# A change to a kernel

A Trainium2 kernel in raw Bass. Each change is traced through the code before it is run; then its result is given, and at the end why.

## The inputs

From the reference program:

~~~python
kernel_name = 'mk_conv_seq_d2_conv_nhwc256_r4_bc0e19'
~~~

The reference program's inputs, by name, type and shape:

~~~text
x: float32 [16, 56, 56, 64]
L0_conv_gamma: float32 [64]
L0_conv_beta: float32 [64]
L1_conv_n1_g: float32 [64]
L1_conv_n1_b: float32 [64]
L1_conv_n2_g: float32 [64]
L1_conv_n2_b: float32 [64]
L1_conv_w1: float32 [2, 8, 8, 8]
L1_conv_b1: float32 [2, 8, 8]
L1_conv_w2: float32 [2, 8, 8, 8]
L1_conv_b2: float32 [2, 8, 8]
L1_conv_mw1: float32 [64, 256]
L1_conv_mb1: float32 [256]
L1_conv_mw2: float32 [256, 64]
L1_conv_mb2: float32 [64]
~~~

## The kernel

This version passes the check below. Parts that the changes do not touch are left out, as marked.

~~~python
from contextlib import ExitStack
import numpy as np
import concourse.bass as bass
from concourse import mybir
F32 = mybir.dt.float32
F32R = mybir.dt.float32r
I32 = mybir.dt.int32
ALU = mybir.AluOpType
ACT = mybir.ActivationFunctionType
AX_X = mybir.AxisListType.X
B, H, W, C = 16, 56, 56, 64
N_TOK = B * H * W
NB = 8
BS = C // NB
HID = 4 * C
KF = H // 2 + 1
PAIRS = B // 2
ROWS = 2 * H
FREE = W * C
WP = W // 2
CH = C // 2
KR = 2 * KF
KHP = (KF + 1) // 2
SPEC = KF * KF
EPS_COV, EPS_LN, LAM = 1e-3, 1e-5, 0.01
HH = HID // 2
RSQRT_GUESS = 1597463007.0
SLICES = 7
SW = W // SLICES
S1, S2, L1, L2, INVW, TR, B_CHUNKS = 0, 8, 16, 24, 32, 40, 56
A_CHUNKS, C_CHUNKS = 14, 42
RING_A, RING_B, RING_C = 2, 4, 2
C_ACT, C_DVE = 28, 14
def first(i):
    return isinstance(i, int) and i == 0
def last_pair(i):
    return isinstance(i, int) and i == PAIRS - 1
def tr_at(k):
    return TR + k if k < 4 else TR + 4 + 2 * (k - 4)
def fin_at(k):
    return TR + 5 + 2 * k if k < 4 else TR + 8 + k
L1_DVE = (4, 6)
B_READERS = [("act",)] * B_CHUNKS
# ... lines 44 to 49 left out
def b_done(who, k):
    return sum(who in readers for readers in B_READERS[:k + 1])
B_ACT, B_DVE = (b_done(who, B_CHUNKS - 1) for who in ("act", "dve"))
X_BESIDE = {1: [[0], [], [1], []], 2: [[2], [], [3], []], 3: [[4], [5], [6], []]}
def lo_done(s):
    return 1 if s == 0 else 2 * s
def out_done(s):
    return C_DVE if s == SLICES - 1 else 2 * s + 3
def c_reader(k):
    if k == 0:
        return "dve", lo_done(0)
    s, j = (k - 1) // 6, (k - 1) % 6
    if j < 4:
        return "act", 4 * s + j + 1
    if j == 4 and s < SLICES - 1:
        return "dve", lo_done(s + 1)
    return "dve", out_done(s)
CONST_COLS = {"f1": 2 * KR, "f2": 4 * KF, "invw": 2 * 224, "invh": ROWS, "mask1": 128, "mask2": 128,
              "below": C, "minus": C, "ident": 128}
PARAM_COLS = {"w1": 256, "w2": 256, "mw1": HID, "mw2": 2 * 128, "beta": C, "g1": C, "b1": C, "mb2": C,
              "fb2": 256, "gamma": 1, "g2": 1, "b2": 1, "fb1": 2, "mb1": 2}
def offsets(cols):
    at, out = 0, {}
    for name, n in cols.items():
        out[name] = (at, at + n)
        at += n
    return out, at
def build(nc, x, consts, params, out):
# ... lines 78 to 81 left out
    with ExitStack() as ctx:
        def sb(name, shape, dtype=F32):
            return ctx.enter_context(nc.sbuf_tensor(name, shape, dtype))
        def sem(name):
            return ctx.enter_context(nc.semaphore(name))
        cst = sb("cst", [128, c_n])
        prm = sb("prm", [128, p_n])
        def cc(name, rows=128):
            return cst[0:rows, c_at[name][0]:c_at[name][1]]
        def pp(name, rows=128):
            return prm[0:rows, p_at[name][0]:p_at[name][1]]
        ident = cc("ident")
# ... lines 94 to 101 left out
        CW = 130
# ... lines 103 to 107 left out
        n2 = sb("n2", [ROWS, FREE])
        xT = sb("xT", [128, WP * ROWS])
        u_r = sb("u_r", [128, CH * 2 * KR])
        p_y = sb("p_y", [128, KHP * 256])
        o_g = sb("o_g", [128, FREE])
        n2T = sb("n2T", [128, 2, 4 * ROWS], F32R)
        hid = sb("hid", [HH, 2, 2, 4 * ROWS])
        oslice = sb("oslice", [ROWS, 2, SW * C])
        layer2 = sb("layer2", [2 * KR, L2_BUFS, 512])
        over = sb("over", [2 * KR, L2_BUFS, 512])
        under = sb("under", [2 * KR, L2_BUFS, 512])
        neg_lam = sb("neg_lam", [128, 1])
        stats = sb("stats", [ROWS, W, 6])
        small = sb("small", [ROWS, 10, W])
        psum = ctx.enter_context(nc.psum_tensor("psum", [128, 8, 512], F32))
# ... lines 123 to 145 left out
        DV_WEIGHTS = 7
        DV_MEAN = DV_WEIGHTS + 11
        DV_COV = DV_MEAN + 1
        DV_DIAG = DV_COV + 4 * (C - 1) - 1 + 3
        DV_W = DV_DIAG + 1 + 3 * 3 + 2
        DV_WY = DV_W + 2
        DV_ALL = DV_WY + 1
        PE_MEAN, PE_HB = 3, 4
        xbuf = [xin, ybuf, fbuf, n2]
        cent = [hbuf, rbuf]
        x_in, pe_a, pe_b, pe_c = sem("x_in"), sem("pe_a"), sem("pe_b"), sem("pe_c")
        a_act, a_dve = sem("a_act"), sem("a_dve")
        b_act, b_dve = sem("b_act"), sem("b_dve")
        c_act, c_dve = sem("c_act"), sem("c_dve")
        ln_step = [sem("ln1_step"), sem("ln2_step")]
        norm_step = [sem("norm1_step"), sem("norm2_step")]
        h0_step, h0_half = sem("h0_step"), sem("h0_half")
        shrunk, y_ready = sem("shrunk"), sem("y_ready")
        n1_ready, h_ready, r_ready = sem("n1_ready"), sem("h_ready"), sem("r_ready")
        n2_ready, f_biased, hi_ready = sem("n2_ready"), sem("f_biased"), sem("hi_ready")
        stored = [sem("stored0"), sem("stored1")]
        ring_a = [psum[:, j, :] for j in range(RING_A)]
        ring_b = [psum[:, RING_A + j, :] for j in range(RING_B)]
        ring_c = [psum[:, RING_A + RING_B + j, :] for j in range(RING_C)]
        u_v = u_r[0:ROWS, :].rearrange("p (m j) -> p m j", j=CH)
        r_v = u_r[:, 0:W * 64].rearrange("p (w m) -> p w m", m=64)
# ... lines 172 to 177 left out
        def quarter(q, cols):
            return slice(q * WP // 4 * cols, (q + 1) * WP // 4 * cols)
        def bc(ap2, n):
            return ap2.unsqueeze(2).broadcast_to((ROWS, n, C))
        def row(name, n):
            return pp(name, ROWS).unsqueeze(1).broadcast_to((ROWS, n, C))
        def layer_1_parts(k):
# ... lines 185 to 189 left out
        def turn_copy(copy, v, k):
            w0, n = TURN_WP[k]
            t = ring_b[tr_at(k) % RING_B][64 * v:64 * v + KR, 0:n * 128].rearrange("p (w b c) -> p b w c", b=2, c=C)
            g = o_g[:].rearrange("p (w v c) -> p w v c", v=2, c=C)
            for b in range(2):
                last = copy(g[C * b:C * b + KR, w0:w0 + n, v, :], t[:, b])
            return last
        with nc.Block() as block:
            @block.sync
            def _(sp):
                def load_for_covariance():
                    for q in range(4):
                        sp.dma_start(xin[:, quarter(q, 2 * C)], x_v[0][:, quarter(q, 2 * C)]).then_inc(s_first[q], 16)
                    for t in range(1, PAIRS):
                        if t >= 4:
                            sp.wait_ge(s_cent, t - 3)
                        sp.dma_start(xbuf[t % 4][:], x_v[t]).then_inc(s_x[t % 4], 16)
                        if t == 2:
                            sp.dma_start(cst[:], consts).then_inc(s_cst, 16)
                        if t == 3:
                            sp.dma_start(prm[:], params).then_inc(s_prm, 16)
                def load(p):
                    src = x_v[p] if isinstance(p, int) else x_v[bass.ds(p, 1)].rearrange("o p f -> (o p) f")
                    sp.dma_start(xin[:], src).then_inc(x_in, 16)
                def store(p, s):
                    sp.wait_ge(c_dve, p * C_DVE + out_done(s))
                    o = out_v[p] if isinstance(p, int) else out_v[bass.ds(p, 1)].rearrange("o p f -> (o p) f")
                    sp.dma_start(o[:, s * SW * C:(s + 1) * SW * C], oslice[:, s % 2, :]).then_inc(stored[s % 2], 16)
                load_for_covariance()
                sp.wait_ge(s_cent, PAIRS - 3)
                load(0)
                sp.wait_ge(pe_a, 7)
                load(1)
                sp.wait_ge(pe_a, A_CHUNKS + 7)
                load(2)
                with sp.Fori(1, PAIRS - 2) as i:
                    sp.wait_ge(pe_a, (i + 1) * A_CHUNKS + 7)
                    load(i + 2)
                    for s in range(SLICES):
                        store(i - 1, s)
                for p in range(PAIRS - 3, PAIRS):
                    for s in range(SLICES):
                        store(p, s)
                sp.wait_ge(stored[0], 16 * 4 * PAIRS)
                sp.wait_ge(stored[1], 16 * 3 * PAIRS)
            @block.gpsimd
            def _(pool):
                nc.gpsimd.memset(pilot_w[:], 1.0 / ROWS).then_inc(s_ones, 1)
                for t in cent:
                    nc.gpsimd.memset(t[:].rearrange("p (w k) -> p w k", k=CW)[:, :, 2 * C:CW], 1.0).then_inc(s_ones, 1)
                nc.gpsimd.memset(neg_lam[:], -LAM).then_inc(s_ones, 1)
                nc.gpsimd.memset(wy[:], 0.0).then_inc(s_ones, 1)
                nc.gpsimd.memset(o_g[:], 0.0).then_inc(s_ones, 1)
                nc.gpsimd.memset(u_r[:], 0.0).then_inc(s_ones, 1)
                h3, y3, r3, f3 = (t.rearrange("p (w c) -> p w c", c=C) for t in (h_nat, ybuf[:], r_nat, fbuf[:]))
                def bias_h(i):
                    for k in range(1 if first(i) else 2):
                        h = h3[:, k * WP:(k + 1) * WP]
                        pool.wait_ge(n1_ready, i * 2 + k + (1 if first(i) else 0))
                        nc.gpsimd.tensor_tensor(h, h, row("b1", WP), ALU.add).then_inc(h_ready, 1)
                def residual(i):
                    if not isinstance(i, int) or i > 0:
                        pool.wait_ge(b_dve, i * B_DVE)
                    pool.wait_ge(h_ready, i * 2 + 1)
                    nc.gpsimd.tensor_tensor(r3, h3, y3, ALU.add).then_inc(r_ready, 1)
                def bias_f(i):
                    if last_pair(i):
                        for k in range(2):
                            pool.wait_ge(n2_ready, 2 * i + k + 1)
                            f = f3[:, k * WP:(k + 1) * WP]
                            nc.gpsimd.tensor_tensor(f, f, row("mb2", WP), ALU.add).then_inc(f_biased, 1)
                    else:
                        pool.wait_ge(n2_ready, 2 * i + 2)
                        nc.gpsimd.tensor_tensor(f3, f3, row("mb2", W), ALU.add).then_inc(f_biased, 1)
                def shrunk_sum(i):
                    for c in range(8):
                        half, k = c // 4, c % 4
                        n = L2_KP[k] * 128
                        pool.wait_ge(shrunk, i * 8 + c + 1)
                        yk = y_v[0:2 * KR, 4 * k:4 * k + L2_KP[k], :].rearrange("p k (m h j) -> p h k m j", h=2, j=CH)[:, half]
                        a, b = (m[:, c % L2_BUFS, 0:n].rearrange("p (k m j) -> p k m j", m=4, j=CH) for m in (over, under))
                        nc.gpsimd.tensor_tensor(yk, a, b, ALU.subtract).then_inc(y_ready, 1)
                pool.wait_ge(s_prm, 16)
                bias_h(0)
                pool.wait_ge(h0_half, 1)
                residual(0)
                shrunk_sum(0)
                bias_h(1)
                with pool.Fori(1, PAIRS - 1) as i:
                    residual(i)
                    bias_f(i - 1)
                    shrunk_sum(i)
                    bias_h(i + 1)
                residual(PAIRS - 1)
                bias_f(PAIRS - 2)
                shrunk_sum(PAIRS - 1)
                bias_f(PAIRS - 1)
            @block.vector
            def _(dve):
                def rsqrt_newton(r, v, t, link):
                    link(nc.vector.tensor_scalar(r.bitcast(I32), v.bitcast(I32), -0.5, RSQRT_GUESS, ALU.mult, ALU.add))
                    for _ in range(3):
                        link(nc.vector.tensor_tensor(t, r, r, ALU.mult))
                        link(nc.vector.scalar_tensor_tensor(t, v, -0.5, t, ALU.mult, ALU.mult))
                        link(nc.vector.scalar_tensor_tensor(r, t, 1.5, r, ALU.add, ALU.mult))
                def covariance_and_factor():
                    count = [0]
                    def link(ins, wait=True):
                        ins.then_inc(s_dve, 1)
                        count[0] += 1
# ... lines 300 to 312 left out
                    def centre(t):
                        dve.wait_ge(s_x[t % 4], 16 * (t // 4) + (0 if t % 4 == 0 else 16))
                        if t >= 2:
                            dve.wait_ge(s_gram, t - 1)
                        centred(t, slice(0, WP * CW), slice(0, FREE)).then_inc(s_cent, 1)
                    for q in range(4):
                        if q > 0:
# ... lines 320 to 329 left out
                    link(nc.vector.tensor_scalar(mw1s[:], pp("mw1"), pp("g2"), None, ALU.mult))
# ... lines 331 to 387 left out
                LN_LINKS = 17
# ... lines 389 to 399 left out
                    def need(n):
                        dve.wait_ge(ln_step[ln], i * LN_LINKS + n + (LN_LINKS if half == 1 else 0))
# ... lines 402 to 415 left out
                def norm_count(i, ln, n):
                    return i * (4 if ln == 0 else 2) + n
                def half_w(t, k):
                    return t[:, k * WP * C:(k + 1) * WP * C].rearrange("p (w c) -> p w c", c=C)
                def subtract_mean(src, dst, ln, k):
                    nc.vector.tensor_tensor(half_w(dst, k), half_w(src, k), bc(small[:, 5 * ln, k * WP:(k + 1) * WP], WP),
                                            ALU.subtract).then_inc(norm_step[ln], 1)
# ... lines 423 to 432 left out
                def ln1_subtract(i, k):
                    subtract_mean(ybuf, h_nat, 0, k)
                def ln1_rstd(i, k):
                    multiply_rstd(h_nat, i, 0, k).then_inc(norm_step[0], 1)
                def ln1_gain(i, k):
                    dve.wait_ge(norm_step[0], norm_count(i, 0, 2 * k + 2))
                    return nc.vector.tensor_tensor(half_w(h_nat, k), half_w(h_nat, k), row("g1", WP), ALU.mult)
                def ln1_last(i, k):
                    ln1_gain(i, k).then_inc(n1_ready, 1)
                def ln2(i):
                    mean_rstd(i, 1)
                    for k in range(2):
                        subtract_mean(fbuf, n2, 1, k)
                        multiply_rstd(n2, i, 1, k).then_inc(n2_ready, 1)
                def ev_whiten(i, ks):
                    if not isinstance(i, int) or i > 0:
                        dve.wait_ge(r_ready, i)
                    for k in ks:
                        dve.wait_ge(pe_a, i * A_CHUNKS + 7 + k + 1)
                        nc.vector.tensor_tensor(
                            ybuf[:, k * 512:(k + 1) * 512].rearrange("p (w c) -> p w c", c=C),
                            ring_a[(k + 7) % RING_A][0:ROWS, :].rearrange("p (w c) -> p w c", c=C),
                            row("beta", 8), ALU.add).then_inc(a_dve, 1)
                def ev_layer_1(i):
                    for k in L1_DVE:
                        dve.wait_ge(pe_b, i * B_CHUNKS + L1 + k + 1)
                        for dst, src, bias in layer_1_parts(k):
                            last = nc.vector.tensor_scalar(dst, src, bias, 0.0, ALU.add, ALU.max)
                        last.then_inc(b_dve, 1)
                def ev_layer_2(i, half, ks):
                    for k in ks:
                        c = 4 * half + k
                        dve.wait_ge(pe_b, i * B_CHUNKS + L2 + c + 1)
                        if c >= L2_BUFS or not isinstance(i, int) or i > 0:
                            dve.wait_ge(shrunk, i * 8 + c - L2_BUFS + 1)
                        n = L2_KP[k] * 128
                        nc.vector.tensor_tensor(
                            layer2[:, c % L2_BUFS, 0:n].rearrange("p (k m) -> p k m", m=128),
                            ring_b[c % RING_B][0:2 * KR, 0:n].rearrange("p (k m) -> p k m", m=128),
                            pp("fb2", 2 * KR)[:, 128 * half:128 * half + 128].unsqueeze(1).broadcast_to((2 * KR, n // 128, 128)),
                            ALU.add).then_inc(b_dve, 1)
                def ev_rest(i, s):
                    k = 0 if s == 0 else 5 + 6 * (s - 1)
                    dve.wait_ge(pe_c, i * C_CHUNKS + k + 1)
                    for v in range(2):
                        dve.wait_ge(hi_ready, i * 2 * SLICES + 2 * s + v + 1)
                        last = nc.vector.tensor_tensor(n2T[C * (1 - v):C * (1 - v) + C, v, :],
                                                       ring_c[k % RING_C][C * v:C * v + C, 0:4 * ROWS],
                                                       n2T[C * v:C * v + C, v, :].bitcast(F32), ALU.subtract)
                    last.then_inc(c_dve, 1)
                def ev_mlp(i, s):
                    k = 6 + 6 * s if s < SLICES - 1 else C_CHUNKS - 1
                    dve.wait_ge(pe_c, i * C_CHUNKS + k + 1)
                    if s == 0:
                        dve.wait_ge(f_biased, i + 1)
                    if s == 3 and last_pair(i):
                        dve.wait_ge(f_biased, i + 2)
                    uses = 4 if s % 2 == 0 else 3
                    if s >= 2 or not isinstance(i, int) or i > 0:
                        dve.wait_ge(stored[s % 2], 16 * (i * uses + s // 2))
                    nc.vector.tensor_tensor(oslice[:, s % 2, :], ring_c[k % RING_C][0:ROWS, :],
                                            fbuf[:, s * SW * C:(s + 1) * SW * C], ALU.add).then_inc(c_dve, 1)
                def ev_turn(i, ks):
                    for k in ks:
                        dve.wait_ge(pe_b, i * B_CHUNKS + tr_at(k) + 1)
                        turn_copy(nc.vector.tensor_copy, 1, k).then_inc(b_dve, 1)
                def ev_inv_h(i, k):
                    if k == 0:
                        dve.wait_ge(r_ready, i + 1)
                    if k % 4 == 0 and not first(i):
                        dve.wait_ge(c_dve, (i - 1) * C_DVE + (out_done(3) if k == 0 else C_DVE))
                    at = fin_at(k)
                    dve.wait_ge(pe_b, i * B_CHUNKS + at + 1)
                    nc.vector.tensor_tensor(fbuf[:, k * 7 * C:(k + 1) * 7 * C], ring_b[at % RING_B][0:ROWS, 0:7 * C],
                                            r_nat[:, k * 7 * C:(k + 1) * 7 * C], ALU.add).then_inc(b_dve, 1)
                def ln2_stats(i, k):
                    dve.wait_ge(b_dve, i * B_DVE + b_done("dve", fin_at(k)))
                    last = stat_w(fbuf, range(7 * k, 7 * k + 7))
                    if k == 7 or k == 3 and last_pair(i):
                        last.then_inc(ln_step[1], 1)
                def step(i, ahead, behind):
                    def slice_(s, before, after):
                        before()
                        if behind and s < SLICES - 1:
                            ev_rest(i - 1, s + 1)
                        after()
                        if behind:
                            ev_mlp(i - 1, s)
                    def next_(what, *args):
                        if ahead:
                            what(i + 1, *args)
                    if behind:
                        for k in range(1, 8):
                            ln2_stats(i - 1, k)
                        ln2(i - 1)
                    next_(ev_whiten, [0, 1])
                    ev_layer_1(i)
                    if behind:
                        ev_rest(i - 1, 0)
                    slice_(0, lambda: next_(ev_whiten, [2, 3, 4, 5]), lambda: next_(ev_whiten, [6]))
                    slice_(1, lambda: (ev_layer_2(i, 0, [0, 1]), next_(ln1_stats, [0]), ev_layer_2(i, 0, [2])),
                           lambda: (ev_layer_2(i, 0, [3]), next_(ln1_stats, [1])))
                    slice_(2, lambda: (next_(ln1_stats, [2]), ev_layer_2(i, 1, [0]), next_(ln1_stats, [3]),
                                       ev_layer_2(i, 1, [1, 2])),
                           lambda: (ev_layer_2(i, 1, [3]), next_(ln1_stats, [4])))
                    slice_(3, lambda: (next_(ln1_stats, [5, 6, 7]), next_(mean_rstd, 0)), lambda: next_(ln1_subtract, 0))
                    slice_(4, lambda: (next_(ln1_rstd, 0), next_(ln1_last, 0)), lambda: next_(ln1_subtract, 1))
                    slice_(5, lambda: (next_(ln1_rstd, 1), ev_turn(i, [0, 1, 2])),
                           lambda: (ev_turn(i, [3]), next_(ln1_last, 1)))
                    def end_of_filter(ks):
                        for k in ks:
                            ev_turn(i, [4 + k])
                            ev_inv_h(i, k)
                            if not ahead and k > 0:
                                ln2_stats(i, k - 1)
                                if k == 3:
                                    ln2_stats(i, 3)
                    slice_(6, lambda: end_of_filter([0, 1, 2]), lambda: end_of_filter([3]))
                    if ahead:
                        ev_inv_h(i, 4)
                        ln2_stats(i, 0)
                        for k in range(5, 8):
                            ev_inv_h(i, k)
                def last_mlp(i):
                    mean_rstd(i, 1, 0)
                    subtract_mean(fbuf, n2, 1, 0)
                    multiply_rstd(n2, i, 1, 0).then_inc(n2_ready, 1)
                    ev_rest(i, 0)
                    for k in range(4, 8):
# ... lines 562 to 571 left out
                    subtract_mean(fbuf, n2, 1, 1)
                    multiply_rstd(n2, i, 1, 1).then_inc(n2_ready, 1)
                    ev_rest(i, 3)
                    ev_mlp(i, 2)
# ... lines 576 to 593 left out
                    nc.vector.tensor_tensor(half_w(h_nat, 1), half_w(h_nat, 1), row("b1", WP), ALU.add).then_inc(h0_half, 1)
# ... lines 595 to 602 left out
            def _(pe):
# ... lines 604 to 631 left out
                        last = nc.tensor.matmul(hb_ps[:, m:m + 1], pp("mw1", C)[:, HH * m:HH * m + HH], pp("b2", C),
                                                start=True, stop=True)
                    last.then_inc(s_pe, 1)
                def factor():
                    for k in range(C - 1):
                        j = max(k - 1, 0)
                        rows = elim[:, j % 2, k:k + C + 1]
                        pe.wait_ge(s_dve, DV_COV + 4 * j)
                        one = nc.tensor.matmul(rowk_ps[k % 2], ident[0:C, k:k + 1].broadcast_to((C, C)), rows,
                                               start=True, stop=(k == 0))
                        if k > 0:
                            pe.wait_ge(s_dve, DV_COV + 4 * j + 2)
                            one = nc.tensor.matmul(rowk_ps[k % 2], ahead_v[:, j % 2:j % 2 + 1].broadcast_to((C, C)),
                                                   rows, start=False, stop=True)
                        one.then_inc(s_pe, 1)
                        if k % 2 == 0 and 8 <= k < 8 + 2 * 7:
                            transpose_x(0, [(k - 8) // 2])
                    pe.wait_ge(s_dve, DV_W)
                    nc.tensor.transpose(wt_ps, ediag[:], ident[0:C, 0:C]).then_inc(s_pe, 1)
# ... lines 651 to 661 left out
                def free_c(i, k):
                    j = k - RING_C
                    if j < 0:
                        if isinstance(i, int) and i == 0:
                            return ring_c[k % RING_C]
                        who, n = c_reader(j + C_CHUNKS)
                        i = i - 1
                    else:
                        who, n = c_reader(j)
                    if who == "act":
                        pe.wait_ge(c_act, i * C_ACT + n)
                    else:
                        pe.wait_ge(c_dve, i * C_DVE + n)
                    return ring_c[k % RING_C]
# ... lines 676 to 741 left out
                def inv_w(i, ks):
                    for k in ks:
                        pe.wait_ge(y_ready, i * 8 + 4 + k // 2 + 1)
                        t = free_b(i, INVW + k)
                        for j in range(min(2, KHP - 2 * k)):
                            kp = 2 * k + j
                            n = min(2, KF - 2 * kp)
                            for r in range(2):
                                last = nc.tensor.matmul(t[:, j * 224:j * 224 + n * 112],
                                                        y_v[0:n * KR, kp, 128 * r:128 * r + 128],
                                                        inverse(r, n), start=(r == 0), stop=(r == 1))
                        last.then_inc(pe_b, 1)
                def turn(i, ks):
                    pe.wait_ge(b_act, i * B_ACT + b_done("act", TR - 1))
                    for k in ks:
                        t = free_b(i, tr_at(k))
                        w0, n = TURN_WP[k]
                        for j in range(n):
                            last = nc.tensor.transpose(t[:, j * 128:j * 128 + 128],
                                                       u_r[:, (w0 + j) * 128:(w0 + j + 1) * 128], ident)
                        last.then_inc(pe_b, 1)
                def inv_h(i, k):
                    pe.wait_ge(b_act, i * B_ACT + b_done("act", tr_at(k)))
                    pe.wait_ge(b_dve, i * B_DVE + b_done("dve", tr_at(k)))
                    t = free_b(i, fin_at(k))
                    nc.tensor.matmul(t[0:ROWS, 0:7 * C], cc("invh", GR), o_g[0:GR, k * 7 * C:(k + 1) * 7 * C],
                                     start=True, stop=True).then_inc(pe_b, 1)
                def transpose_n(i, s):
                    k = 0 if s == 0 else 5 + 6 * (s - 1)
                    if s == 0:
                        pe.wait_ge(n2_ready, 2 * i + 1)
                    if s == 3:
                        pe.wait_ge(n2_ready, 2 * i + 2)
                    t = free_c(i, k)
                    for j in range(4):
                        w = 4 * s + j
                        last = nc.tensor.transpose(t[:, j * ROWS:(j + 1) * ROWS], n2[:, w * 128:w * 128 + 128],
                                                   ident[0:ROWS, 0:ROWS])
                    last.then_inc(pe_c, 1)
                def mlp(i, s, fill):
                    pe.wait_ge(c_dve, i * C_DVE + lo_done(s))
                    for v in range(2):
                        for m in range(2):
                            if m == 1:
                                fill(v)
                            t = free_c(i, 1 + 6 * s + 2 * v + m)
                            for wt, p in ((mw1h, 0), (mw1l, 1)):
                                last = nc.tensor.matmul(t[:, 0:4 * ROWS], wt[:, HH * m:HH * m + HH], n2T[:, v, :],
                                                        start=(p == 0), stop=(p == 1))
                            last.then_inc(pe_c, 1)
                    fill(2)
                    if s < SLICES - 1:
                        transpose_n(i, s + 1)
                    fill(3)
                    k = 6 + 6 * s if s < SLICES - 1 else C_CHUNKS - 1
                    t = free_c(i, k)
                    pe.wait_ge(c_act, i * C_ACT + 4 * s + 4)
                    for w in range(SW):
                        at, zeros = (w * C, 32) if w < SW - 1 else (w * C - 32, 0)
                        for m in range(2):
                            last = nc.tensor.matmul(t[0:ROWS, at:at + 96],
                                                    hid[:, m, w % 2, (w // 2) * ROWS:(w // 2 + 1) * ROWS],
                                                    pp("mw2")[:, 128 * m + zeros:128 * m + zeros + 96],
                                                    start=(w == 0 and m == 0), stop=(w == SW - 1 and m == 1),
                                                    skip_group_check=True)
                    last.then_inc(pe_c, 1)
                def step(i, ahead, ahead2, behind):
                    def slice_(s, fill):
                        if behind:
                            mlp(i - 1, s, fill)
                        else:
                            for j in range(4):
                                fill(j)
                    def whiten_next(j):
                        if ahead and j < 3:
                            whiten(i + 1, [4 + j])
                    def and_x(s, what):
                        def both(j):
                            what(j)
                            if ahead2:
                                transpose_x(i + 2, X_BESIDE[s][j])
                        return both
                    dft_h(i)
                    if ahead:
                        whiten(i + 1, [0])
                    dft_w(i)
                    if ahead:
                        whiten(i + 1, [1])
                    layer_1(i)
                    if behind:
                        transpose_n(i - 1, 0)
                    if ahead:
                        whiten(i + 1, [2, 3])
                    slice_(0, whiten_next)
                    slice_(1, and_x(1, lambda j: layer_2(i, 0, j)))
                    slice_(2, and_x(2, lambda j: layer_2(i, 1, j)))
                    slice_(3, and_x(3, lambda j: inv_w(i, [j])))
                    slice_(4, lambda j: inv_w(i, [4 + j]))
                    slice_(5, lambda j: turn(i, [j]))
                    slice_(6, lambda j: (turn(i, [4 + j]), inv_h(i, j)))
                    for k in range(4, 8):
                        inv_h(i, k)
                covariance()
                factor()
                pe.wait_ge(s_dve, DV_WY)
                pe.wait_ge(s_ones, MEMSETS)
                whiten(0, range(7))
# ... lines 849 to 851 left out
                    step(i, True, True, True)
                step(PAIRS - 2, True, False, True)
                step(PAIRS - 1, False, False, True)
                transpose_n(PAIRS - 1, 0)
                for s in range(SLICES):
                    mlp(PAIRS - 1, s, lambda j: None)
            @block.scalar
            def _(act):
                def ev_x(i, ks):
                    for k in ks:
                        act.wait_ge(pe_a, i * A_CHUNKS + k + 1)
                        nc.scalar.activation(xT[:, k * 4 * ROWS:(k + 1) * 4 * ROWS], ring_a[k % RING_A][:, 0:4 * ROWS],
                                             ACT.Identity, bias=negm[:]).then_inc(a_act, 1)
                def ev_dft_h(i):
                    for k in range(8):
                        act.wait_ge(pe_b, i * B_CHUNKS + S1 + k + 1)
                        nc.scalar.copy(u_v[:, :, 4 * k:4 * k + 4],
                                       ring_b[k % RING_B][0:ROWS, 0:8 * KR].rearrange("p (j m) -> p m j", j=4)
                                       ).then_inc(b_act, 1)
                def ev_dft_w(i):
                    for k in range(8):
                        act.wait_ge(pe_b, i * B_CHUNKS + S2 + k + 1)
                        n = min(4, KF - 4 * k)
                        t = ring_b[k % RING_B][:, 0:n * 4 * KF].rearrange("p (k s h w) -> p s h k w", s=2, h=2, w=KF)
# ... lines 876 to 880 left out
                def ev_layer_1(i):
                    for k in range(8):
                        if k not in L1_DVE:
                            act.wait_ge(pe_b, i * B_CHUNKS + L1 + k + 1)
                            for dst, src, bias in layer_1_parts(k):
                                last = nc.scalar.activation(dst, src, ACT.Relu, bias=bias)
                            last.then_inc(b_act, 1)
                def ev_inv_w(i, ks):
                    for k in ks:
                        act.wait_ge(pe_b, i * B_CHUNKS + INVW + k + 1)
                        if k < 7:
                            src = ring_b[k % RING_B][:, 0:448].rearrange("p (j w m) -> p w j m", j=2, m=4)
# ... lines 893 to 896 left out
                        nc.scalar.copy(dst, src).then_inc(b_act, 1)
                def ev_turn(i, ks):
                    for k in ks:
                        act.wait_ge(pe_b, i * B_CHUNKS + tr_at(k) + 1)
                        turn_copy(nc.scalar.copy, 0, k).then_inc(b_act, 1)
                def ev_n2(i, s):
                    k = 0 if s == 0 else 5 + 6 * (s - 1)
                    act.wait_ge(pe_c, i * C_CHUNKS + k + 1)
                    for v in range(2):
                        nc.scalar.copy(n2T[C * v:C * v + C, v, :],
                                       ring_c[k % RING_C][C * v:C * v + C, 0:4 * ROWS]).then_inc(hi_ready, 1)
                def gelu(i, s, fill):
                    for q in range(4):
                        k = 1 + 6 * s + q
                        act.wait_ge(pe_c, i * C_CHUNKS + k + 1)
                        nc.scalar.activation(hid[:, q % 2, q // 2, :], ring_c[k % RING_C][:, 0:4 * ROWS], ACT.Gelu,
                                             bias=hbias[:, q % 2:q % 2 + 1]).then_inc(c_act, 1)
                        if q % 2 == 0:
                            fill(q // 2)
                    fill(2)
                    if s < SLICES - 1:
                        ev_n2(i, s + 1)
                    fill(3)
                def shrink(i, c):
                    n = L2_KP[c % 4] * 128
                    v = layer2[:, c % L2_BUFS, 0:n]
                    act.wait_ge(b_dve, i * B_DVE + b_done("dve", L2 + c))
                    if c >= L2_BUFS or not isinstance(i, int) or i > 0:
                        act.wait_ge(y_ready, i * 8 + c - L2_BUFS + 1)
                    nc.scalar.activation(over[:, c % L2_BUFS, 0:n], v, ACT.Relu, bias=neg_lam[0:2 * KR, :])
                    nc.scalar.activation(under[:, c % L2_BUFS, 0:n], v, ACT.Relu, bias=neg_lam[0:2 * KR, :],
                                         scale=-1.0).then_inc(shrunk, 1)
                def step(i, ahead2, behind):
                    def slice_(s, fill):
                        if behind:
                            gelu(i - 1, s, fill)
                        else:
                            for j in range(4):
                                fill(j)
                    def x_next(s, j):
                        if ahead2:
                            ev_x(i + 2, X_BESIDE[s][j])
                    def shrink_late(s, j):
                        x_next(s, j)
                        c = 4 * (s - 1) + j - 1
                        if c >= 0:
                            shrink(i, c)
                    def first_inv_w(j):
                        if j == 0:
                            shrink(i, 7)
                        ev_inv_w(i, [j])
                        x_next(3, j)
                    ev_dft_h(i)
                    ev_dft_w(i)
                    ev_layer_1(i)
                    if behind:
                        ev_n2(i - 1, 0)
                    slice_(0, lambda j: None)
                    slice_(1, lambda j: shrink_late(1, j))
                    slice_(2, lambda j: shrink_late(2, j))
                    slice_(3, first_inv_w)
                    slice_(4, lambda j: ev_inv_w(i, [4 + j]))
                    slice_(5, lambda j: ev_turn(i, [j]))
                    slice_(6, lambda j: ev_turn(i, [4 + j]))
# ... lines 961 to 974 left out
GR = C + KR
L2_KP = [4, 4, 4, KHP - 12]
L2_BUFS = 2
MEMSETS = 7
L1_PARTS = [(0, 15), (15, KF)]
TURN_WP = [(7 * (k // 2) + (0 if k % 2 == 0 else 4), 4 if k % 2 == 0 else 3) for k in range(8)]
def constants():
    at, n = offsets(CONST_COLS)
    c = np.zeros((128, n), np.float32)
    def put(name, m):
        c[:m.shape[0], at[name][0]:at[name][1]] = m.reshape(m.shape[0], -1)
# ... lines 986 to 1031 left out
def layout(i):
    at, n = offsets(PARAM_COLS)
    p = np.zeros((128, n), np.float32)
    def put(name, m):
        p[:m.shape[0], at[name][0]:at[name][1]] = m.reshape(m.shape[0], -1)
    def rows(v):
        return np.broadcast_to(v.reshape(1, -1), (128, v.size))
    G = CH // BS
    w1 = i["L1_conv_w1"].reshape(2, 2, G, BS, BS)
    w2 = i["L1_conv_w2"].reshape(2, 2, G, BS, BS)
# ... lines 1042 to 1049 left out
    for r in range(2):
        for ro in range(2):
            part = ro if r == 0 else 1 - ro
            a[:, r, :, :, :, ro] = w2[part].transpose(1, 2, 0, 3)[None, :, :, :, None, None, :]
    put("w2", a.reshape(128, -1))
    put("mw1", np.tile(i["L1_conv_mw1"], (2, 1)))
    m = np.zeros((HH, 2, 128), np.float32)
    m[:, :, 32:32 + C] = i["L1_conv_mw2"].reshape(2, HH, C).transpose(1, 0, 2)
    put("mw2", m)
    put("beta", rows(i["L0_conv_beta"]))
    put("g1", rows(i["L1_conv_n1_g"]))
    put("b1", rows(i["L1_conv_n1_b"]))
    put("mb2", rows(i["L1_conv_mb2"]))
    fb2 = i["L1_conv_b2"].reshape(2, 2, CH).transpose(1, 0, 2)
    put("fb2", rows(np.broadcast_to(fb2[:, :, None, :], (2, 2, 2, CH))))
    put("gamma", i["L0_conv_gamma"].reshape(C, 1))
    put("g2", np.tile(i["L1_conv_n2_g"], 2).reshape(128, 1))
    put("b2", np.tile(i["L1_conv_n2_b"], 2).reshape(128, 1))
    fb1 = i["L1_conv_b1"].reshape(2, 2, CH).transpose(0, 2, 1)
    put("fb1", np.broadcast_to(fb1[None], (2, 2, CH, 2)).reshape(128, 2))
    put("mb1", i["L1_conv_mb1"].reshape(2, HH).T)
    return p
def kernel(**inputs):
    import numpy as _np
# ... lines 1074 to 1078 left out
    aps = {k: nc.dram_tensor(k, v.shape, F32, kind="ExternalInput").ap() for k, v in arrays.items()}
    out = nc.dram_tensor("out_dram", (B, H, W, C), F32, kind="ExternalOutput").ap()
# ... lines 1081 to 1084 left out
~~~

## The check

Each version is built for the chip and then run in the instruction-level simulator with its race detector on. The run must end, and the outputs must be finite and agree with the reference within bounds. A version can fail by a data race, a semaphore race, a deadlock, NaN or inf, wrong values, a read of memory that it has not written, or a refusal by the build. The simulator fills memory that was never written with NaN and refuses most reads of bytes that still belong to an earlier tile.

## Change 1, to the kernel above

~~~diff
--- before.py
+++ after.py
@@ -28,9 +28,9 @@
 SLICES = 7
 SW = W // SLICES
 S1, S2, L1, L2, INVW, TR, B_CHUNKS = 0, 8, 16, 24, 32, 40, 56
-A_CHUNKS, C_CHUNKS = 14, 42
+A_CHUNKS = 14
 RING_A, RING_B, RING_C = 2, 4, 2
-C_ACT, C_DVE = 28, 14
+C_ACT, C_DVE = 35, 14
 def first(i):
     return isinstance(i, int) and i == 0
 def last_pair(i):
@@ -55,18 +55,29 @@
     return 1 if s == 0 else 2 * s
 def out_done(s):
     return C_DVE if s == SLICES - 1 else 2 * s + 3
+def gelu_done(s, q):
+    return 5 * s + q + 1
+def turned_done(s):
+    return 5 * s + 5
+C_ORDER = [("n2", 0, 0)]
+for _s in range(SLICES):
+    C_ORDER += [("hid", _s, 0), ("hid", _s, 1)]
+    if _s > 0:
+        C_ORDER.append(("out", _s - 1, 0))
+    C_ORDER += [("hid", _s, 2), ("hid", _s, 3)]
+    if _s < SLICES - 1:
+        C_ORDER.append(("n2", _s + 1, 0))
+    C_ORDER.append(("mlp", _s, 0))
+C_ORDER.append(("out", SLICES - 1, 0))
+C_CHUNKS = len(C_ORDER)
+C_AT = {what: k for k, what in enumerate(C_ORDER)}
 def c_reader(k):
-    if k == 0:
-        return "dve", lo_done(0)
-    s, j = (k - 1) // 6, (k - 1) % 6
-    if j < 4:
-        return "act", 4 * s + j + 1
-    if j == 4 and s < SLICES - 1:
-        return "dve", lo_done(s + 1)
-    return "dve", out_done(s)
+    what, s, q = C_ORDER[k]
+    return {"n2": ("dve", lo_done(s)), "hid": ("act", gelu_done(s, q)),
+            "mlp": ("act", turned_done(s)), "out": ("dve", out_done(s))}[what]
 CONST_COLS = {"f1": 2 * KR, "f2": 4 * KF, "invw": 2 * 224, "invh": ROWS, "mask1": 128, "mask2": 128,
               "below": C, "minus": C, "ident": 128}
-PARAM_COLS = {"w1": 256, "w2": 256, "mw1": HID, "mw2": 2 * 128, "beta": C, "g1": C, "b1": C, "mb2": C,
+PARAM_COLS = {"w1": 256, "w2": 256, "mw1": HID, "mw2": 2 * C, "beta": C, "g1": C, "b1": C, "mb2": 1,
               "fb2": 256, "gamma": 1, "g2": 1, "b2": 1, "fb1": 2, "mb1": 2}
 def offsets(cols):
     at, out = 0, {}
@@ -112,6 +123,7 @@
         o_g = sb("o_g", [128, FREE])
         n2T = sb("n2T", [128, 2, 4 * ROWS], F32R)
         hid = sb("hid", [HH, 2, 2, 4 * ROWS])
+        mlp_t = sb("mlp_t", [128, 2, 4 * ROWS])
         oslice = sb("oslice", [ROWS, 2, SW * C])
         layer2 = sb("layer2", [2 * KR, L2_BUFS, 512])
         over = sb("over", [2 * KR, L2_BUFS, 512])
@@ -162,7 +174,7 @@
         h0_step, h0_half = sem("h0_step"), sem("h0_half")
         shrunk, y_ready = sem("shrunk"), sem("y_ready")
         n1_ready, h_ready, r_ready = sem("n1_ready"), sem("h_ready"), sem("r_ready")
-        n2_ready, f_biased, hi_ready = sem("n2_ready"), sem("f_biased"), sem("hi_ready")
+        n2_ready, hi_ready = sem("n2_ready"), sem("hi_ready")
         stored = [sem("stored0"), sem("stored1")]
         ring_a = [psum[:, j, :] for j in range(RING_A)]
         ring_b = [psum[:, RING_A + j, :] for j in range(RING_B)]
@@ -252,15 +264,6 @@
                         pool.wait_ge(b_dve, i * B_DVE)
                     pool.wait_ge(h_ready, i * 2 + 1)
                     nc.gpsimd.tensor_tensor(r3, h3, y3, ALU.add).then_inc(r_ready, 1)
-                def bias_f(i):
-                    if last_pair(i):
-                        for k in range(2):
-                            pool.wait_ge(n2_ready, 2 * i + k + 1)
-                            f = f3[:, k * WP:(k + 1) * WP]
-                            nc.gpsimd.tensor_tensor(f, f, row("mb2", WP), ALU.add).then_inc(f_biased, 1)
-                    else:
-                        pool.wait_ge(n2_ready, 2 * i + 2)
-                        nc.gpsimd.tensor_tensor(f3, f3, row("mb2", W), ALU.add).then_inc(f_biased, 1)
                 def shrunk_sum(i):
                     for c in range(8):
                         half, k = c // 4, c % 4
@@ -277,13 +280,10 @@
                 bias_h(1)
                 with pool.Fori(1, PAIRS - 1) as i:
                     residual(i)
-                    bias_f(i - 1)
                     shrunk_sum(i)
                     bias_h(i + 1)
                 residual(PAIRS - 1)
-                bias_f(PAIRS - 2)
                 shrunk_sum(PAIRS - 1)
-                bias_f(PAIRS - 1)
             @block.vector
             def _(dve):
                 def rsqrt_newton(r, v, t, link):
@@ -472,7 +472,7 @@
                             pp("fb2", 2 * KR)[:, 128 * half:128 * half + 128].unsqueeze(1).broadcast_to((2 * KR, n // 128, 128)),
                             ALU.add).then_inc(b_dve, 1)
                 def ev_rest(i, s):
-                    k = 0 if s == 0 else 5 + 6 * (s - 1)
+                    k = C_AT["n2", s, 0]
                     dve.wait_ge(pe_c, i * C_CHUNKS + k + 1)
                     for v in range(2):
                         dve.wait_ge(hi_ready, i * 2 * SLICES + 2 * s + v + 1)
@@ -481,12 +481,8 @@
                                                        n2T[C * v:C * v + C, v, :].bitcast(F32), ALU.subtract)
                     last.then_inc(c_dve, 1)
                 def ev_mlp(i, s):
-                    k = 6 + 6 * s if s < SLICES - 1 else C_CHUNKS - 1
+                    k = C_AT["out", s, 0]
                     dve.wait_ge(pe_c, i * C_CHUNKS + k + 1)
-                    if s == 0:
-                        dve.wait_ge(f_biased, i + 1)
-                    if s == 3 and last_pair(i):
-                        dve.wait_ge(f_biased, i + 2)
                     uses = 4 if s % 2 == 0 else 3
                     if s >= 2 or not isinstance(i, int) or i > 0:
                         dve.wait_ge(stored[s % 2], 16 * (i * uses + s // 2))
@@ -513,11 +509,11 @@
                 def step(i, ahead, behind):
                     def slice_(s, before, after):
                         before()
+                        if behind and s > 0:
+                            ev_mlp(i - 1, s - 1)
                         if behind and s < SLICES - 1:
                             ev_rest(i - 1, s + 1)
                         after()
-                        if behind:
-                            ev_mlp(i - 1, s)
                     def next_(what, *args):
                         if ahead:
                             what(i + 1, *args)
@@ -548,6 +544,8 @@
                                 if k == 3:
                                     ln2_stats(i, 3)
                     slice_(6, lambda: end_of_filter([0, 1, 2]), lambda: end_of_filter([3]))
+                    if behind:
+                        ev_mlp(i - 1, SLICES - 1)
                     if ahead:
                         ev_inv_h(i, 4)
                         ln2_stats(i, 0)
@@ -767,7 +765,7 @@
                     nc.tensor.matmul(t[0:ROWS, 0:7 * C], cc("invh", GR), o_g[0:GR, k * 7 * C:(k + 1) * 7 * C],
                                      start=True, stop=True).then_inc(pe_b, 1)
                 def transpose_n(i, s):
-                    k = 0 if s == 0 else 5 + 6 * (s - 1)
+                    k = C_AT["n2", s, 0]
                     if s == 0:
                         pe.wait_ge(n2_ready, 2 * i + 1)
                     if s == 3:
@@ -784,26 +782,30 @@
                         for m in range(2):
                             if m == 1:
                                 fill(v)
-                            t = free_c(i, 1 + 6 * s + 2 * v + m)
+                            t = free_c(i, C_AT["hid", s, 2 * v + m])
                             for wt, p in ((mw1h, 0), (mw1l, 1)):
                                 last = nc.tensor.matmul(t[:, 0:4 * ROWS], wt[:, HH * m:HH * m + HH], n2T[:, v, :],
                                                         start=(p == 0), stop=(p == 1))
                             last.then_inc(pe_c, 1)
+                        if v == 0 and s > 0:
+                            mlp_out(i, s - 1)
                     fill(2)
                     if s < SLICES - 1:
                         transpose_n(i, s + 1)
                     fill(3)
-                    k = 6 + 6 * s if s < SLICES - 1 else C_CHUNKS - 1
-                    t = free_c(i, k)
-                    pe.wait_ge(c_act, i * C_ACT + 4 * s + 4)
-                    for w in range(SW):
-                        at, zeros = (w * C, 32) if w < SW - 1 else (w * C - 32, 0)
-                        for m in range(2):
-                            last = nc.tensor.matmul(t[0:ROWS, at:at + 96],
-                                                    hid[:, m, w % 2, (w // 2) * ROWS:(w // 2 + 1) * ROWS],
-                                                    pp("mw2")[:, 128 * m + zeros:128 * m + zeros + 96],
-                                                    start=(w == 0 and m == 0), stop=(w == SW - 1 and m == 1),
-                                                    skip_group_check=True)
+                    t = free_c(i, C_AT["mlp", s, 0])
+                    pe.wait_ge(c_act, i * C_ACT + gelu_done(s, 3))
+                    for m in range(2):
+                        for v in range(2):
+                            last = nc.tensor.matmul(t[C * v:C * v + C, 0:4 * ROWS], pp("mw2")[:, C * m:C * m + C],
+                                                    hid[:, m, v, :], start=(m == 0), stop=(m == 1))
+                    last.then_inc(pe_c, 1)
+                def mlp_out(i, s):
+                    t = free_c(i, C_AT["out", s, 0])
+                    pe.wait_ge(c_act, i * C_ACT + turned_done(s))
+                    for w in range(SW // 2):
+                        last = nc.tensor.transpose(t[0:ROWS, w * 128:w * 128 + 128],
+                                                   mlp_t[:, s % 2, w * ROWS:(w + 1) * ROWS], ident)
                     last.then_inc(pe_c, 1)
                 def step(i, ahead, ahead2, behind):
                     def slice_(s, fill):
@@ -839,7 +841,11 @@
                     slice_(4, lambda j: inv_w(i, [4 + j]))
                     slice_(5, lambda j: turn(i, [j]))
                     slice_(6, lambda j: (turn(i, [4 + j]), inv_h(i, j)))
-                    for k in range(4, 8):
+                    for k in range(4, 6):
+                        inv_h(i, k)
+                    if behind:
+                        mlp_out(i - 1, SLICES - 1)
+                    for k in range(6, 8):
                         inv_h(i, k)
                 covariance()
                 factor()
@@ -855,6 +861,7 @@
                 transpose_n(PAIRS - 1, 0)
                 for s in range(SLICES):
                     mlp(PAIRS - 1, s, lambda j: None)
+                mlp_out(PAIRS - 1, SLICES - 1)
             @block.scalar
             def _(act):
                 def ev_x(i, ks):
@@ -900,14 +907,14 @@
                         act.wait_ge(pe_b, i * B_CHUNKS + tr_at(k) + 1)
                         turn_copy(nc.scalar.copy, 0, k).then_inc(b_act, 1)
                 def ev_n2(i, s):
-                    k = 0 if s == 0 else 5 + 6 * (s - 1)
+                    k = C_AT["n2", s, 0]
                     act.wait_ge(pe_c, i * C_CHUNKS + k + 1)
                     for v in range(2):
                         nc.scalar.copy(n2T[C * v:C * v + C, v, :],
                                        ring_c[k % RING_C][C * v:C * v + C, 0:4 * ROWS]).then_inc(hi_ready, 1)
                 def gelu(i, s, fill):
                     for q in range(4):
-                        k = 1 + 6 * s + q
+                        k = C_AT["hid", s, q]
                         act.wait_ge(pe_c, i * C_CHUNKS + k + 1)
                         nc.scalar.activation(hid[:, q % 2, q // 2, :], ring_c[k % RING_C][:, 0:4 * ROWS], ACT.Gelu,
                                              bias=hbias[:, q % 2:q % 2 + 1]).then_inc(c_act, 1)
@@ -917,6 +924,10 @@
                     if s < SLICES - 1:
                         ev_n2(i, s + 1)
                     fill(3)
+                    k = C_AT["mlp", s, 0]
+                    act.wait_ge(pe_c, i * C_CHUNKS + k + 1)
+                    nc.scalar.activation(mlp_t[:, s % 2, :], ring_c[k % RING_C][:, 0:4 * ROWS], ACT.Identity,
+                                         bias=pp("mb2")).then_inc(c_act, 1)
                 def shrink(i, c):
                     n = L2_KP[c % 4] * 128
                     v = layer2[:, c % L2_BUFS, 0:n]
@@ -1053,17 +1064,15 @@
             a[:, r, :, :, :, ro] = w2[part].transpose(1, 2, 0, 3)[None, :, :, :, None, None, :]
     put("w2", a.reshape(128, -1))
     put("mw1", np.tile(i["L1_conv_mw1"], (2, 1)))
-    m = np.zeros((HH, 2, 128), np.float32)
-    m[:, :, 32:32 + C] = i["L1_conv_mw2"].reshape(2, HH, C).transpose(1, 0, 2)
-    put("mw2", m)
+    put("mw2", i["L1_conv_mw2"].reshape(2, HH, C).transpose(1, 0, 2))
     put("beta", rows(i["L0_conv_beta"]))
     put("g1", rows(i["L1_conv_n1_g"]))
     put("b1", rows(i["L1_conv_n1_b"]))
-    put("mb2", rows(i["L1_conv_mb2"]))
     fb2 = i["L1_conv_b2"].reshape(2, 2, CH).transpose(1, 0, 2)
     put("fb2", rows(np.broadcast_to(fb2[:, :, None, :], (2, 2, 2, CH))))
     put("gamma", i["L0_conv_gamma"].reshape(C, 1))
     put("g2", np.tile(i["L1_conv_n2_g"], 2).reshape(128, 1))
+    put("mb2", np.tile(i["L1_conv_mb2"], 2).reshape(128, 1))
     put("b2", np.tile(i["L1_conv_n2_b"], 2).reshape(128, 1))
     fb1 = i["L1_conv_b1"].reshape(2, 2, CH).transpose(0, 2, 1)
     put("fb1", np.broadcast_to(fb1[None], (2, 2, CH, 2)).reshape(128, 2))
~~~

### Trace

1. Hunks in order.
 - Constants: C_ACT goes 28→35, C_DVE stays 14, and C_CHUNKS is derived from C_ORDER.
 - C_ORDER, C_AT and c_reader: the ring_c chunk order and the reader of each chunk. PARAM_COLS: mw2 256→128 columns, mb2 64→1.
 - New SBUF `mlp_t` [128, 2, 448]; semaphore f_biased is gone.
 - Pool: `bias_f` and its waits on n2_ready are gone.
 - DVE: ev_rest and ev_mlp take new indices; ev_mlp(s-1) moves after `before()` of slice s; ev_mlp(6) follows slice 6.
 - PE: the second MLP product gives [64, 448] halves; mlp_out transposes mlp_t; mlp_out(6) sits between inv_h 5 and inv_h 6.
 - ACT: an Identity with bias mb2 writes mlp_t. Host layout of mw2 and mb2.

2. Chunk table. Index 0 is n2(0), 1 to 4 are hid(0,0..3), 5 is n2(1), 6 is mlp(0), 7 and 8 are hid(1,0) and hid(1,1), 9 is out(0), 10 and 11 are hid(1,2) and hid(1,3), 12 is n2(2), 13 is mlp(1). The total is 7+28+7+7 = 49, so the last two are 47 = mlp(6) and 48 = out(6). PE emits hid 0, hid 1, `mlp_out(i, s - 1)`, hid 2, hid 3, n2, mlp, which matches the table.

3. 49 is odd and RING_C is 2. Does chunk 0 of the next pair overwrite slot 0 while chunk 48, also slot 0, is being read? `free_c(i, 0)` looks up c_reader(47), ACT 35, which is the reader of the other slot. However, transpose_n(i,0) first has `pe.wait_ge(n2_ready, 2 * i + 1)`. DVE raises that in ln2(i), or in last_mlp, after ev_mlp(i-1,6) in its own order, and the Trainium skill's TensorE page gives VectorE a strict FIFO queue. In steps with ahead, ev_inv_h(i,4) also waits for c_dve of all 14. Chunk 1 waits for c_reader(48) and follows chunk 0's ACT wait, so both slots are covered. No fault rests on this.

4. Counts. ACT per slice makes four gelus plus one Identity, 5·7 = 35. DVE order is rest0, rest1, mlp0, rest2, mlp1, ..., mlp5, mlp6. mlp0 is the 3rd = out_done(0), rest2 the 4th = lo_done(2), mlp6 the 14th. This is the order of the old code too, so the printed calls in last_mlp (ev_rest(3), ev_mlp(2)) keep their values.

5. Values. Product: lhsT is mw2[:, C*m:+64] and rhs is hid[:, m, v, :], giving 64 × 448 at partitions 64v. The two open groups lie in different quadrants of one bank; by the Trainium skill's PSUM page such groups are independent, since `start` clears bits only in the quadrants written. Hid column j*112+row of v is image column 8s+2j+v. The transpose puts partition 64v+c at column 128j+64v+c, which is (2j+v)*64+c. Four transposes fill 512 columns, which ev_mlp reads in full. mb2 is tiled twice over 64 rows, matching the partitions. Values are right.

6. Removed waits. bias_f was the only Pool writer of fbuf in the loop, so ev_mlp now reads what DVE itself wrote. ev_inv_h(i,0) overwrites w 0..27 after c_dve out_done(3) = 9, and by slice 6 ev_mlp(4) is already issued. ev_inv_h(i,4) waits for 14, and ev_mlp(6) is placed before it. Nothing is lost here.

7. mlp_t has two slots by s%2. The ACT write for s=2 waits for pe_c of mlp(2), which PE issues after mlp_out(1), and that after mlp_out(0), which read slot 0. Closed by PE order. Space grows by 3584 B less 764 B; the total cannot be formed from printed lines.

8. Liveness of the new ring waits in slice 1 with behind. What does PE need before each fill? In mlp(i-1,1): hid(1,0) k=7 waits for the reader of 5, DVE lo_done(1). Then fill(0). hid(1,1) k=8 waits for the reader of 6, ACT turned. out(0) k=9 waits for the reader of 7, ACT. hid(1,2) k=10 waits for the reader of 8, ACT. Then fill(1). hid(1,3) k=11 waits for the reader of 9, `"out": ("dve", out_done(s))`, so c_dve ≥ 14(i-1)+3. Only after that comes fill(2).

9. Who gives that third c_dve? ev_mlp(i-1,0), which now stands after `before()` of slice 1. That `before` is `ev_layer_2(i, 0, [0, 1]), next_(ln1_stats, [0]), ev_layer_2(i, 0, [2])`. The last waits for pe_b ≥ 56i+24+2+1 = 56i+27. The fills are layer_2(i, 0, j); its body is left out, but eight calls cover the eight chunks 24..31, which suggests one each. Then after fill(1) pe_b is 56i+26 and 27 comes from fill(2), behind hid(1,3). PE would wait for DVE and DVE for PE.

10. Does this rest only on an unseen body? Slice 5 has the same shape with printed bodies. DVE `before` has `ev_turn(i, [0, 1, 2])`; the k=2 trip waits for pe_b ≥ 56i+tr_at(2)+1 = 56i+43. PE raises it in `turn(i, [2])`, called as fill(2) after hid(5,3). free_c for hid(5,3) has j = the index of out(4), DVE out_done(4) = 11. ev_mlp(i-1,4) is that 11th increment and follows `before()` in slice 5. PE has passed only turn 0 and 1, so pe_b is 56i+42. The cycle is closed on printed lines, on every schedule, as each queue runs its waits in order.

11. Why the old order did not do this: old hid(s,3) was index 4+6s, whose j is hid(s,1), read by ACT. The old DVE-read mlp chunk gated hid(s+1,1) and was read at the end of slice s, before the next `before()`. The move of ev_mlp behind `before()` together with the new out chunk makes the cycle.

12. Could a later pair or a missing `behind` avoid it? step(0) has no behind part, so it passes. The first step with behind=True, pair 1 beside pair 0, reaches slice 1 and, failing that, slice 5. Slice 6 has it again: end_of_filter([0,1,2]) needs inv_h(i,2) from fill(2).

13. Weighing: steps 3 to 7 show no race and no wrong value. The cycle in steps 9 and 10 is certain and is met in the first overlapped pair. The forecast is a deadlock between PE in free_c for hid(s,3) and DVE in the `before` part of the same slice.

Verdict before the run: it deadlocks (chance of passing: 4 in 100).

### Result

The version deadlocked.

~~~text
DeadlockException: Deadlock detected!
simulate(): machine quiescent with 35 timeline(s) still parked — deadlock:
  core 0 I-1445: parked on SemWait { wait: SyncWait { sync_type: semaphore, id: 120, ant_name: Some("pe_b"), wait_mode: sem_ge_reg, wait_value: None, wait_reg: Some("DVE_tmp_1441") }, receive_overhead_ns: 11 }
  core 0 I-258: parked on SemWait { wait: SyncWait { sync_type: semaphore, id: 134, ant_name: Some("shrunk"), wait_mode: sem_ge_reg, wait_value: None, wait_reg: Some("Pool_tmp_255") }, receive_overhead_ns: 35 }
  core 0 I-3438: parked on SemWait { wait: SyncWait { sync_type: semaphore, id: 127, ant_name: Some("c_dve"), wait_mode: sem_ge_reg, wait_value: None, wait_reg: Some("PE_tmp_3435") }, receive_overhead_ns: 29 }
[cut]
~~~

## Trying a fix

Steps 8 to 10 found it: DVE_tmp_1441 waits on `pe_b`, PE_tmp_3435 on `c_dve`, and Pool_tmp_255 on `shrunk` starves behind them. The message is cut and prints no counts. The repair must put `ev_mlp(i - 1, s - 1)` ahead of `before()`, which also covers slices 5 and 6.

~~~diff
--- before.py
+++ after.py
@@ -509,7 +509,7 @@
                 def step(i, ahead, behind):
                     def slice_(s, before, after):
-                        before()
                         if behind and s > 0:
                             ev_mlp(i - 1, s - 1)
+                        before()
                         if behind and s < SLICES - 1:
                             ev_rest(i - 1, s + 1)
~~~

`out(s-1)` needs only fill(0), whose ring readers finish in earlier slices, and `gelu` of hid(s,0). The DVE therefore frees it before PE reaches hid(s,3). The `c_dve` order stays rest, out, rest, so 14 and `out_done` hold. `mlp_out(6)` needs ring reads from slice 6's `before()` only. The risks are the left-out lines of `last_mlp` and a value or race fault that the deadlock hid; both look small. Chance of passing: 86 in 100.

The patched version passed the check.

The run confirms that the cycle is gone; a chip was not tried. The patch cures it. The DVE can no longer run any of `before()` ahead of `ev_mlp`. Three claims fail. "must put" is too strong: calls that need no chunk later than `fill(1)` may stay ahead, since PE issues `fill(1)` before its wait for hid(s,3). "needs only fill(0)" omits ACT's `turned_done(s - 1)`, for which `mlp_out(i, s - 1)` waits, and "only" for `mlp_out(6)` likewise omits `turned_done(6)`. The claim on `fill(0)`'s ring readers guesses at `free_b`, left out. `c_reader(j + C_CHUNKS)` still names the other bank's reader.

## Why change 1 failed

The deciding rule comes from the code: each engine runs its waits in program order, and here each awaited increment lies behind the other engine's wait. Before the change, the four hid chunks of a slice waited for no DVE read that stood behind the same slice's `before()`. A chip would hang too, since the Trainium skill's page on hangs lists unsatisfiable semaphore waits as a cause; not run.

The trace in hindsight. The forecast of a deadlock was right, and step 10 is the deciding step that holds on printed bodies. One false detail stands in step 6, "ev_inv_h(i,0) overwrites w 0..27": it writes w 0 to 6, and calls 0 to 3 together cover 0 to 27, all behind the one wait at k=0. Step 9 rested on the left-out body of `layer_2`, as it said. Step 12 did not name slice 2, whose `before()` likely also needs a `fill(2)` chunk. The patched version keeps the 49-chunk ring, `mlp_t` and the removed `f_biased` waits, which supports steps 3 to 7 in the simulator only.

To carry over. When a change gives a ring chunk a new reader or moves that read later in its engine's program, find which chunk reuses the bank and check that nothing ahead of the read waits for work the producer issues at or after that reuse.
